# A change to a kernel

A Trainium2 kernel in raw Bass. Each change is traced through the code before it is run; then its result is given, and at the end why.

## The inputs

The reference program's inputs, by name, type and shape:

~~~text
x: float32 [8, 100, 256]
ctx_2048: float32 [8, 1444, 256]
mask_BxSxS2_ff0: float32 [8, 100, 1444]
mask_BxS2_bk0: bool [8, 1444]
L0_xattn_decay: float32 []
L0_xattn_W_in: float32 [256, 256]
L0_xattn_b_in: float32 [256]
L0_xattn_W_out: float32 [256, 256]
L0_xattn_b_out: float32 [256]
L0_xattn_gamma: float32 [256]
L0_xattn_beta: float32 [256]
L0_ffn_gate_weight: float32 [16, 256]
L0_ffn_gate_up_weights: float32 [16, 352, 256]
L0_ffn_down_weights: float32 [16, 256, 176]
L0_ffn_shared_gate_up: float32 [704, 256]
L0_ffn_shared_down: float32 [256, 352]
L1_ffn_gate_weight: float32 [8, 256]
L1_ffn_gate_lora_A: float32 [16, 256]
L1_ffn_gate_lora_B: float32 [8, 16]
L1_ffn_gate_up_proj: float32 [8, 256, 256]
L1_ffn_down_proj: float32 [8, 128, 256]
L1_ffn_gup_lora_A: float32 [8, 16, 256]
L1_ffn_gup_lora_B: float32 [8, 256, 16]
L1_ffn_down_lora_A: float32 [8, 16, 128]
L1_ffn_down_lora_B: float32 [8, 256, 16]
L2_xattn_Wq: float32 [256, 256]
L2_xattn_bq: float32 [256]
L2_xattn_Wk: float32 [256, 256]
L2_xattn_bk: float32 [256]
L2_xattn_Wv: float32 [256, 256]
L2_xattn_bv: float32 [256]
L2_ffn_gate_weight: float32 [32, 256]
L2_ffn_gate_up_proj: float32 [32, 192, 256]
L2_ffn_down_proj: float32 [32, 256, 96]
L2_ffn_similarity: float32 [32, 32]
L3_ffn_Wr: float32 [32, 256]
L3_ffn_U: float32 [32, 256, 16]
L3_ffn_V: float32 [32, 16, 256]
L3_ffn_attr: float32 [32, 32]
L3_ffn_Wa: float32 [1, 32]
~~~

## The kernel

This version passes the check below. Parts that the changes do not touch are left out, as marked.

~~~python
from contextlib import ExitStack
import numpy as np
import concourse.bass as bass
from concourse import mybir
F32 = mybir.dt.float32
BF16 = mybir.dt.bfloat16
U32 = mybir.dt.uint32
U8 = mybir.dt.uint8
ACT = mybir.ActivationFunctionType
ALU = mybir.AluOpType
AX = mybir.AxisListType
B, Q, D, T = 8, 100, 256, 1444
TOK = B * Q
DM = D // 128
HT = TOK // 2
PAST = T - Q
HEADS, HD = 16, 16
SETS, GRP, PAD = 4, 4, 32
VW = HD + 1
LN_EPS = 1e-5
FAR = -1.0e30
FULL = PAST // 128
NCH = 12
CA = (T - FULL * 128) // 2
CB = (PAST - FULL * 128, Q)
AW = T // 3 + 1
# ... lines 27 to 29 left out
        self.name, self.E, self.K, self.C, self.shared, self.gated = name, experts, top, chunks, shared, gated
        self.rep = 128 // experts
        self.cols = DM * (2 if gated else 1) * 128
FFN0 = Ffn("l0", 16, 4, 25, shared=3)
FFN1 = Ffn("l1", 8, 2, 8)
# ... lines 35 to 39 left out
def xn_count(name, b=B):
    return NORMS.index(name) * B + b
# ... lines 42 to 45 left out
def w_count(r):
    return ROUTERS.index(r) * 2 + 2
class Chain:
    def __init__(self, eng, sem):
        self.eng, self.sem, self.n, self.base = eng, sem, 0, 0
    def add(self, ins):
        ins.then_inc(self.sem, 1)
        self.n += 1
    def wait(self):
        self.eng.wait_ge(self.sem, self.base + self.n)
    def link(self, ins):
        self.add(ins)
        self.wait()
    def enter(self, i, first, per):
        self.base = (i - first) * per
        self.n0 = self.n
# ... lines 62 to 65 left out
def build(nc, d, out):
    ctx = ExitStack()
    with ctx:
        def sb(name, shape, dt=F32):
            return ctx.enter_context(nc.sbuf_tensor("sb_" + name, shape, dt))
        sems = {}
        def sem(name):
            if name not in sems:
                sems[name] = ctx.enter_context(nc.semaphore(name))
            return sems[name]
        x = sb("x", [Q, B, D])
        xn = sb("xn", [Q, B, D])
        xnT = sb("xnT", [128, DM, TOK])
        yT = sb("yT", [128, DM, TOK])
        ident = sb("ident", [128, 128])
        flip = sb("flip", [128, 128])
        identb = sb("identb", [Q, Q], BF16)
# ... lines 83 to 88 left out
        rstd = sb("rstd", [Q, B])
        wgu = [sb(f"wgu{i}", [128, FFN0.cols]) for i in range(2)]
# ... lines 91 to 146 stand in the diff
        first = ar(6440, B * 16, Q).rearrange("p (b j i) -> p b j i", b=B, j=4)
# ... lines 148 to 150 left out
        moved = ar(6700, B * 4, Q).rearrange("p (b j) -> p b j", b=B)
# ... lines 152 to 165 stand in the diff
        vn2 = [ar(5776 + 3072 * i, 3072).rearrange("p (c d) -> p c d", c=NCH) for i in range(2)]
        bias = [ar(11920 + T * i, T, Q) for i in range(2)]
# ... lines 168 to 178 left out
        ssum = ar(26772, 1, Q)
# ... lines 180 to 185 stand in the diff
                sp.dma_start(dst, src, **kw).then_inc(sem(name), 16)
            load("in_x", x[:, :, :], d["x"].rearrange("b q d -> q b d"))
# ... lines 188 to 194 stand in the diff
            load("in_l0w", bout_b, d["b_out"].partition_broadcast(Q))
            load("in_l0w", gam_b, d["gamma"].partition_broadcast(Q))
# ... lines 197 to 209 stand in the diff
            load("in_lora", bdn, d["dnB"])
            load("in_lora", glA, d["glA"])
# ... lines 212 to 215 left out
            sp.wait_ge(sem("zeroed"), 4)
            for e in range(8):
                s = slice(16 * e, 16 * e + 16)
                load("in_blk", bblk[s, :, :].rearrange("p c (g n) -> p c g n", g=2)[:, :, :, s],
                     d["gupB"][e].rearrange("r c g f -> r c g f"))
# ... lines 221 to 229 stand in the diff
                        k = c % 2
                    if not isinstance(c, int) or c >= 2:
                        sp.wait_ge(sem(f.name + "_gu_done"), 2 * c - 2)
                    sp.dma_start(wgu[k][:, 0:f.cols], gu(c)).then_inc(sem(f"{f.name}_wgu{k}"), 16)
                    if not isinstance(c, int) or c >= 2:
                        sp.wait_ge(sem(f.name + "_down_done"), 2 * c - 2)
                    sp.dma_start(wd[k][:, :], dn(c)).then_inc(sem(f"{f.name}_wd{k}"), 16)
                head = 3 if f.C % 2 else 2
                for c in range(head):
                    chunk(c, None)
                if f.C - head > 2:
                    with sp.Fori(0, (f.C - head) // 2) as i:
                        c = i * 2 + head
                        chunk(c, head % 2)
                        chunk(c + 1, (head + 1) % 2)
                else:
                    for c in range(head, f.C):
                        chunk(c, None)
            def dram_chunks(name):
# ... lines 249 to 274 stand in the diff
                    .then_inc(sem(f"{name}_in{k}"), 16)
                sp.dma_start(vn2[k][:, 0:FULL, :], d["ctx"][bass.ds(b, 1), 0:FULL * 128, :]
                             .rearrange("a (c p) d -> p (a c) d", p=128)).then_inc(sem(f"{name}_in{k}"), 16)
                at = FULL * 128
# ... lines 279 to 288 left out
            sp.wait_ge(sem("w_ready"), w_count("l1r"))
# ... lines 290 to 297 left out
            sp.wait_ge(sem("w_ready"), w_count("l2r"))
# ... lines 299 to 309 left out
        def _(pool):
            ch = Chain(pool, sem("pool_own"))
            def wait_register(name, value):
                pool.wait_ge(sem(name), value)
                pool.sem_inc(sem("pool_turns"), 1)
            pool.memset(mhalf[:, :], -0.5).then_inc(sem("mhalf_set"), 1)
            pool.memset(bblk[:, :, :], 0.0).then_inc(sem("zeroed"), 1)
# ... lines 317 to 324 stand in the diff
            pool.affine_select(out=farb[:, :], in_=farb[:, :], pattern=[[-1, Q]], compare_op=ALU.is_ge, fill=FAR,
                               base=0, channel_multiplier=1).then_inc(sem("far_ready"), 1)
            def norm(name):
                pool.wait_ge(sem("stat"), NORMS.index(name) + 1)
                ch.link(pool.tensor_scalar(rstd[:, :], mv[:, :, 1], LN_EPS, None, ALU.add))
# ... lines 330 to 355 stand in the diff
                    wait_register("l1_out", b + 1)
                n = 128 if c < FULL else CA
                pool.tensor_copy(vaug[k][0:n, c, :, 0:HD], vnat[0:n, c, :].rearrange("p (h v) -> p h v", h=HEADS))\
                    .then_inc(sem("l1_vaug"), 1)
                if c == NCH - 1:
                    pool.wait_ge(sem("l1_vaug"), b * NCH + NCH)
                    pool.sem_inc(sem("l1_vfree"), 1)
            def masks(b, nk):
                for h in range(HEADS):
                    wait_register("l1_exp", (b * HEADS + h) * 4 + 8)
                    tail = pr[h % 2][0:CA, FULL:NCH, :]
                    pool.affine_select(out=tail, in_=tail, pattern=[[-CA, 2], [1, Q]], compare_op=ALU.is_ge, fill=0.0,
# ... lines 368 to 378 stand in the diff
                masks(b, 1)
# ... lines 380 to 401 left out
        @block.scalar
# ... lines 403 to 409 stand in the diff
                for j in range(2):
# ... lines 411 to 420 left out
                        .then_inc(sem("w_ready"), 1)
            def ffn(f):
# ... lines 423 to 425 left out
                if f.gated:
                    head = 3 if f.C % 2 else 2
# ... lines 428 to 433 left out
                for m in range(DM):
                    act.wait_ge(sem(f.name + "_down_done"), 2 * f.C)
# ... lines 436 to 479 stand in the diff
            transposed("n5")
            def single(name):
                act.sem_inc(sem(name + "_pt"), 3)
                def body(b, k):
                    act.wait_ge(sem(name + "_max"), b + 1)
                    act.activation(pb[k], sc, ACT.Exp, bias=nmx, accum_out=ssum).then_inc(sem(name + "_exp"), 1)
# ... lines 486 to 512 left out
        @block.tensor
# ... lines 514 to 531 stand in the diff
                if c >= 2:
                    pe.wait_ge(sem("merged"), 2 * (c - 1))
# ... lines 534 to 537 left out
                last.then_inc(sem("lora"), 1)
# ... lines 539 to 559 stand in the diff
                for m in range(DM):
# ... lines 561 to 564 left out
                    pe.wait_ge(sem("xn"), xn_count(name, b + 1))
# ... lines 566 to 589 left out
            def ffn(f):
                nm = f.name
                def gu(c, k, hf):
# ... lines 593 to 597 left out
                    for w in range(2 if f.gated else 1):
                        for m in range(DM):
                            at = (m * 2 + w) * 128 if f.gated else m * 128
# ... lines 601 to 618 left out
                head = 3 if f.C % 2 else 2
                for c in range(head):
                    chunk(c, c % 2, c - 1 if c else None, (c - 1) % 2, c == 1)
                if f.C - head > 2:
                    with pe.Fori(0, (f.C - head) // 2) as i:
                        k0 = head % 2
                        c = i * 2 + head
                        n0 = i + (head // 2 + 1)
# ... lines 627 to 633 left out
                for b in range(B):
# ... lines 635 to 637 left out
                    if b % 2:
                        last.then_inc(sem(nm + "_back"), 1)
            transposes("n2")
            router("n2", "l0", FFN0, 0)
# ... lines 642 to 715 stand in the diff
            ffn(FFN1)
# ... lines 717 to 734 left out
            def single(name, new):
# ... lines 736 to 748 left out
                def values(b, k):
                    pe.wait_ge(sem(name + "_p"), b + 1)
                    at = 0
# ... lines 752 to 783 left out
            pe.wait_ge(sem("w_ready"), w_count("l2r"))
# ... lines 785 to 790 left out
            pe.wait_ge(sem("w_ready"), w_count("l3r"))
# ... lines 792 to 796 left out
        def _(dve):
            ch = Chain(dve, sem("dve_own"))
# ... lines 799 to 817 stand in the diff
            for c in range(FFN1.C):
                dve.wait_ge(sem("lora"), c + 1)
                k = 2 + 2 * (c % 2)
                dve.scalar_tensor_tensor(mgu[:, c, :], ps[:, k, :], 2.0, mgu[:, c, :], ALU.mult, ALU.add).then_inc(sem("merged"), 1)
                dve.scalar_tensor_tensor(mdn[:, c, :], ps[:, k + 1, 0:D], 2.0, mdn[:, c, :], ALU.mult, ALU.add).then_inc(sem("merged"), 1)
# ... lines 823 to 843 left out
            def norm(name, src=x):
                stats(name, src)
                for b in range(B):
                    dve.tensor_scalar(xn[:, b, :], src[:, b, :], mv[:, b, 0:1], rstd[:, b:b + 1], ALU.subtract, ALU.mult)\
# ... lines 848 to 860 stand in the diff
            dve.wait_ge(sem("xn"), xn_count("n0"))
            for j in range(4):
                add(dve.tensor_tensor(xn[:, 2 * j:2 * j + 2, :], xn[:, 2 * j:2 * j + 2, :], ps[0:Q, j, :].rearrange("q (b d) -> q b d", b=2), ALU.add))
            ch.wait()
            link(dve.tensor_tensor(xn[:, :, :], xn[:, :, :], bc(bout_b.unsqueeze(1), [Q, B, D]), ALU.add))
            norm("n1", xn)
            dve.wait_ge(sem("xn"), xn_count("n1"))
# ... lines 868 to 870 left out
            def router(r, f):
# ... lines 872 to 882 left out
                src = v3(rl) if r == "l3r" else v3(rp)
# ... lines 884 to 941 left out
                dve.wait_ge(sem("w_ready"), w_count(r))
# ... lines 943 to 948 left out
            def ffn(f):
                nm = f.name
# ... lines 951 to 962 left out
                head = 3 if f.C % 2 else 2
                if f.C - head <= 2:
                    head = f.C
# ... lines 966 to 977 left out
                for j in range(4):
# ... lines 979 to 983 left out
                    else:
# ... lines 985 to 1003 stand in the diff
                    .then_inc(sem("l1_ofree"), 1)
# ... lines 1005 to 1023 stand in the diff
            norm("n4")
# ... lines 1025 to 1099 left out
        per, f = 128 // experts, f2 // 2
# ... lines 1101 to 1116 left out
    ctx = a["ctx_2048"]
# ... lines 1118 to 1148 left out
~~~

## The check

Each version is built for the chip and then run in the instruction-level simulator with its race detector on. The run must end, and the outputs must be finite and agree with the reference within bounds. A version can fail by a data race, a semaphore race, a deadlock, NaN or inf, wrong values, a read of memory that it has not written, or a refusal by the build. The simulator fills memory that was never written with NaN and refuses most reads of bytes that still belong to an earlier tile. The race detector takes semaphore waits and drains, with what follows from them, as order. Queue order serves between TensorE's matmuls and transposes, except in the row-tile case below; on another engine it does not order a compute instruction's write after an earlier compute instruction's read, whatever the distance. It also counts as data races, when nothing orders them, two engines on one PSUM bank and 32-partition quadrant, reads included; two matmuls from different row tiles of one tiling mode into one bank and quadrant; and two Pool instructions in which different Q7 cores both read or both write the same 16 partitions, the cores being counted from each operand's start partition. A wait on an engine's compute instruction covers its earlier compute instructions. Most reads of SBUF or PSUM bytes last written under another tensor's name are refused, padding included.

## Change 1, to the kernel above

~~~diff
--- before.py
+++ after.py
@@ -91,56 +91,59 @@
         wd = [sb(f"wd{i}", [128, D]) for i in range(2)]
         sg = [sb(f"sg{i}", [128, HT]) for i in range(2)]
         hb = [sb(f"hb{i}", [128, HT]) for i in range(2)]
-        mgu = sb("mgu", [128, FFN1.C, FFN1.cols])
-        mdn = sb("mdn", [128, FFN1.C, D])
         gate = {0: sb("gate0", [128, DM, 16]), 1: sb("gate1", [128, DM, 8]),
                 2: sb("gate2", [128, DM, 32]), 3: sb("gate3", [128, DM, 32])}
         awcol = sb("awcol", [128, 1])
         awmat = sb("awmat", [128, 128])
         simb = sb("simb", [128, 128])
-        arena = sb("arena", [128, 29400])
+        arena = sb("arena", [128, 38912])
+        parts = nc.dram_tensor("parts", (3, B, D, T), BF16).ap()
+        merged_gu = nc.dram_tensor("merged_gu", (FFN1.C, 128, FFN1.cols), F32).ap()
+        merged_dn = nc.dram_tensor("merged_dn", (FFN1.C, 128, D), F32).ap()
         def ar(at, n, p=128):
             return arena[0:p, at:at + n]
         ps = ctx.enter_context(nc.psum_tensor("ps", [128, 8, 512], F32))
-        nat = [ar(3072 * i, 3072).rearrange("p (c d) -> p c d", c=NCH) for i in range(3)]
-        crow = ar(9300, T, 1)
-        krow = ar(10800, T, 1)
-        orow = ar(12300, T, 1)
-        ccol = ar(13800, NCH)
-        dk = ar(13846, 2, 1)
-        cflip = ar(13820, NCH)
-        csum = ar(13840, 2)
-        wkv = ar(13850, DM * B).rearrange("p (m b) -> p m b", m=DM)
-        s1 = ar(13870, DM * B).rearrange("p (m b) -> p m b", m=DM)
-        s1r = ar(13900, DM * B * Q).rearrange("p (m b q) -> p m b q", m=DM, b=B)
-        winT = ar(15600, DM * D).rearrange("p (m e) -> p m e", m=DM)
-        woutT = ar(16200, DM * D).rearrange("p (m e) -> p m e", m=DM)
-        bin_c = ar(16800, DM)
-        bout_b = ar(16810, D, Q)
-        gam_b = ar(17070, D, Q)
-        bet_b = ar(17330, D, Q)
-        ones1 = ar(17600, 128)
-        agup = ar(17800, D)
-        bblk = ar(18060, 2048).rearrange("p (c n) -> p c n", c=FFN1.C)
-        adn = ar(20110, 1024).rearrange("p (c n) -> p c n", c=FFN1.C)
-        bdn = ar(21140, D)
-        glA = ar(21400, D, 16)
-        glB = ar(21660, 8, 16)
-        sim1 = ar(21700, 32, 32)
-        attr_r = ar(21740, 32)
-        wa_b = ar(21780, 32)
-        aw_t = ar(21820, 32)
-        rl = ar(22000, B * 32, Q)
-        rp = ar(22260, B * 32, Q)
-        rmx = ar(22520, B, Q)
-        rsum = ar(22530, B, Q)
-        v8 = ar(22540, B * 8, Q).rearrange("p (b k) -> p b k", b=B)
-        i8 = ar(22610, B * 8, Q).bitcast(U32).rearrange("p (b k) -> p b k", b=B)
-        if8 = ar(22680, B * 8, Q).rearrange("p (b k) -> p b k", b=B)
-        rw = ar(22750, B * 32, Q)
-        rsel = ar(23010, B * 32, Q)
-        wrep = ar(23270, B * 128, Q).rearrange("p (b n) -> p b n", b=B)
-        rtmp = ar(24300, B * 128, Q)
+        ct = [ar(1444 * i, T) for i in range(3)]
+        part = [ar(4332 + 2166 * i, 2166).bitcast(BF16).rearrange("p (t k) -> p t k", t=3) for i in range(3)]
+        rest = [ar(10830 + 1444 * i, T) for i in range(2)]
+        crow = ar(13718, T)
+        krow = ar(15162, T)
+        orow = ar(16606, T)
+        prod = ar(18050, T)
+        dk = ar(19850, 2)
+        csum = ar(19840, 2)
+        wkv = ar(19850, DM * B).rearrange("p (m b) -> p m b", m=DM)
+        s1 = ar(19870, DM * B).rearrange("p (m b) -> p m b", m=DM)
+        s1r = ar(19900, DM * B * Q).rearrange("p (m b q) -> p m b q", m=DM, b=B)
+        winT = ar(21600, DM * D).rearrange("p (m e) -> p m e", m=DM)
+        woutT = ar(22200, DM * D).rearrange("p (m e) -> p m e", m=DM)
+        bin_c = ar(22800, DM)
+        bout_b = ar(22810, D, Q)
+        gam_b = ar(23070, D, Q)
+        bet_b = ar(23330, D, Q)
+        ones1 = ar(23600, 128)
+        agup = ar(23800, D)
+        bblk = ar(24060, 2048).rearrange("p (c n) -> p c n", c=FFN1.C)
+        adn = ar(26110, 1024).rearrange("p (c n) -> p c n", c=FFN1.C)
+        bdn = ar(27140, D)
+        glA = ar(27400, D, 16)
+        glB = ar(27660, 8, 16)
+        sim1 = ar(27700, 32, 32)
+        attr_r = ar(27740, 32)
+        wa_b = ar(27780, 32)
+        aw_t = ar(27820, 32)
+        mgu = ar(31000, FFN1.C * FFN1.cols).rearrange("p (c n) -> p c n", c=FFN1.C)
+        mdn = ar(31000 + FFN1.C * FFN1.cols, FFN1.C * D).rearrange("p (c n) -> p c n", c=FFN1.C)
+        rl = ar(28000, B * 32, Q)
+        rp = ar(28260, B * 32, Q)
+        rmx = ar(28520, B, Q)
+        rsum = ar(28530, B, Q)
+        v8 = ar(28540, B * 8, Q).rearrange("p (b k) -> p b k", b=B)
+        i8 = ar(28610, B * 8, Q).bitcast(U32).rearrange("p (b k) -> p b k", b=B)
+        if8 = ar(28680, B * 8, Q).rearrange("p (b k) -> p b k", b=B)
+        rw = ar(28750, B * 32, Q)
+        rsel = ar(29010, B * 32, Q)
+        wrep = ar(29270, B * 128, Q).rearrange("p (b n) -> p b n", b=B)
         oh = ar(0, B * 8 * 32, Q)
         cand = ar(2100, B * 16 * 32, Q)
         pick = ar(6300, B * 16, Q).rearrange("p (b j i) -> p b j i", b=B, j=4)
@@ -152,14 +155,15 @@
         w8 = ar(6740, B * 8, Q).rearrange("p (b k) -> p b k", b=B)
         secT = ar(6810, TOK)
         scand = ar(7700, B * 128, Q)
-        kpad = [ar(5776 * i, 5776).rearrange("p (s k) -> p s k", s=SETS) for i in range(2)]
-        khi = [ar(11552 + 2888 * i, 2888).bitcast(BF16).rearrange("p (s k) -> p s k", s=SETS) for i in range(2)]
-        vnat = ar(17328, 3072).rearrange("p (c d) -> p c d", c=NCH)
-        vaug = [ar(20400 + 3264 * i, 3264).rearrange("p (c h v) -> p c h v", c=NCH, h=HEADS) for i in range(2)]
-        pr = [ar(26928 + 1200 * i, 1200).rearrange("p (c q) -> p c q", c=NCH) for i in range(2)]
-        xq = [sb(f"xq{i}", [Q, SETS, GRP, PAD]) for i in range(2)]
-        qa = [sb(f"qa{i}", [128, SETS, Q], BF16) for i in range(2)]
-        qb = [sb(f"qb{i}", [128, SETS, Q]) for i in range(2)]
+        kstk = [ar(11552 * i, 11552).bitcast(BF16).rearrange("p (h k) -> p h k", h=HEADS) for i in range(2)]
+        vnat = ar(23104, 3072).rearrange("p (c d) -> p c d", c=NCH)
+        vaug = [ar(26176 + 3264 * i, 3264).rearrange("p (c h v) -> p c h v", c=NCH, h=HEADS) for i in range(2)]
+        pr = [ar(32704 + 1200 * i, 1200).rearrange("p (c q) -> p c q", c=NCH) for i in range(2)]
+        qs = [ar(35104 + 800 * i, 800).bitcast(BF16).rearrange("p (h q) -> p h q", h=HEADS) for i in range(2)]
+        xs = [ar(36704 + 768 * i, 768, Q).bitcast(BF16).rearrange("p (h t r) -> p h t r", h=HEADS, t=6) for i in range(2)]
+        xr = ar(38240, D, Q).rearrange("p (h r) -> p h r", h=HEADS)
+        nm = [ar(38496 + 8 * i, 8, Q).bitcast(BF16) for i in range(2)]
+        ot = ar(38512, SETS * Q)
         den = sb("den", [Q, HEADS])
         att = sb("att", [Q, HEADS, HD])
         ctT = [ar(2888 * i, 2888).rearrange("p (m k) -> p m k", m=DM) for i in range(2)]
@@ -180,6 +184,19 @@
         rsm = ar(26774, 1, Q)
         anym = [ar(26776 + 2 * i, 1, Q) for i in range(2)]
         block = ctx.enter_context(nc.Block())
+        def v_load(eng, b):
+            eng.dma_start(vnat[:, 0:FULL, :], d["ctx"][bass.ds(b, 1), 0:FULL * 128, :]
+                          .rearrange("a (c p) d -> p (a c) d", p=128)).then_inc(sem("in_vnat"), 16)
+            eng.dma_start(vnat[0:CA, FULL:NCH, :], d["ctx"][bass.ds(b, 1), FULL * 128:T, :]
+                          .rearrange("a (c p) d -> p (a c) d", p=CA)).then_inc(sem("in_vnat"), 16)
+        def stack_loads(eng, b, k, s):
+            h = slice(GRP * s, GRP * s + GRP)
+            at = 0
+            for n in (3, 2, 1):
+                for t in range(n):
+                    src = parts[t, bass.ds(b, 1), GRP * HD * s:GRP * HD * (s + 1), :].rearrange("a (h r) k -> (a r) h k", r=HD)
+                    eng.dma_start(kstk[k][at:at + HD, h, :], src).then_inc(sem(f"in_stk{k}{s}"), 16)
+                    at += HD
         @block.sync
         def _(sp):
             def load(name, dst, src, **kw):
@@ -188,7 +205,7 @@
             load("in_const", ident[:, :], d["ident"])
             load("in_const", flip[:, :], d["flip"])
             load("in_const", iota[:, :], d["iota"].partition_broadcast(Q))
-            load("in_decay", dk[0:1, 0:1], d["decay"])
+            load("in_decay", dk[:, 0:1], d["decay"].partition_broadcast(128))
             load("in_l0w", winT, d["winT"].rearrange("(m p) e -> p m e", p=128))
             load("in_l0w", woutT, d["woutT"].rearrange("(m p) e -> p m e", p=128))
             load("in_l0w", bin_c, d["b_in"])
@@ -197,13 +214,10 @@
             load("in_l0w", bet_b, d["beta"].partition_broadcast(Q))
             for n in range(4):
                 load("in_gate", gate[n][:, :, :], d[f"gate{n}T"].rearrange("(m p) e -> p m e", p=128))
-            def nat_load(b):
-                head = T - 11 * 128
-                sp.dma_start(nat[b % 3][:, 0:11, :], d["ctx"][b, head:T, :].rearrange("(c p) d -> p c d", p=128))\
-                    .then_inc(sem(f"in_nat{b % 3}"), 16)
-                sp.dma_start(nat[b % 3][0:head, 11, :], d["ctx"][b, 0:head, :]).then_inc(sem(f"in_nat{b % 3}"), 16)
-            for b in range(3):
-                nat_load(b)
+            def ct_load(u):
+                sp.dma_start(ct[u % 3], d["ctxT"][u // DM, (u % DM) * 128:(u % DM) * 128 + 128, :]).then_inc(sem(f"in_ct{u % 3}"), 16)
+            for u in range(3):
+                ct_load(u)
             load("in_lora", mgu[:, :, :], d["l1_gu"].rearrange("c p n -> p c n"))
             load("in_lora", mdn[:, :, :], d["l1_dn"].rearrange("c p n -> p c n"))
             load("in_lora", agup, d["gupA"])
@@ -221,9 +235,16 @@
                 load("in_blk", adn[s, :, s], d["dnA"][e])
             for j in range(4):
                 load("in_blk", simb[32 * j:32 * j + 32, 32 * j:32 * j + 32], d["sim"])
-            for b in range(3, B):
-                sp.wait_ge(sem("nat_used"), b - 2)
-                nat_load(b)
+            for u in range(DM * B):
+                sp.wait_ge(sem("kl_done"), u + 1)
+                sp.dma_start(parts[:, u // DM, (u % DM) * 128:(u % DM) * 128 + 128, :].rearrange("t p k -> p t k"), part[u % 3])\
+                    .then_inc(sem(f"parts_out{u % 3}"), 16)
+                if u + 3 < DM * B:
+                    sp.wait_ge(sem("rest_done"), u + 1)
+                    ct_load(u + 3)
+            sp.wait_ge(sem("merged"), 2 * FFN1.C)
+            sp.dma_start(merged_gu.rearrange("c p n -> p c n"), mgu).then_inc(sem("merged_out"), 16)
+            sp.dma_start(merged_dn.rearrange("c p n -> p c n"), mdn).then_inc(sem("merged_out"), 16)
             def ffn_loads(f, gu, dn):
                 def chunk(c, k):
                     if k is None:
@@ -249,26 +270,21 @@
                 return (lambda c: d[name + "_gu"][bass.ds(c, 1), :, :].rearrange("a p n -> p (a n)"),
                         lambda c: d[name + "_dn"][bass.ds(c, 1), :, :].rearrange("a p n -> p (a n)"))
             ffn_loads(FFN0, *dram_chunks("l0"))
-            sp.wait_ge(sem("w_ready"), w_count("l0"))
-            sp.wait_ge(sem("pad_ones"), 2)
-            def l1_loads(b, k):
-                sp.wait_ge(sem("l1_out"), b + 1)
-                for g in range(GRP):
-                    sp.dma_start(kpad[k][32 * g:32 * g + HD, :, :],
-                                 d["ctxT"][bass.ds(b, 1), :, :].rearrange("a (s g r) k -> g (a r) s k", s=SETS, g=GRP)[g])\
-                        .then_inc(sem(f"in_kpad{k}"), 16)
-                sp.wait_ge(sem("l1_vfree"), b + 1)
-                sp.dma_start(vnat[:, 0:FULL, :], d["ctx"][bass.ds(b, 1), 0:FULL * 128, :]
-                             .rearrange("a (c p) d -> p (a c) d", p=128)).then_inc(sem("in_vnat"), 16)
-                sp.dma_start(vnat[0:CA, FULL:NCH, :], d["ctx"][bass.ds(b, 1), FULL * 128:T, :]
-                             .rearrange("a (c p) d -> p (a c) d", p=CA)).then_inc(sem("in_vnat"), 16)
-            with sp.Fori(0, B // 2) as i:
-                b = i * 2
-                l1_loads(b, 0)
-                l1_loads(b + 1, 1)
-            sp.wait_ge(sem("merged"), 2 * FFN1.C)
-            ffn_loads(FFN1, lambda c: mgu[:, bass.ds(c, 1), :].rearrange("p a n -> p (a n)"),
-                      lambda c: mdn[:, bass.ds(c, 1), :].rearrange("p a n -> p (a n)"))
+            sp.wait_ge(sem("l1_vfree"), 1)
+            v_load(sp, 1)
+            with sp.Fori(0, (B - 2) // 2) as i:
+                for k in range(2):
+                    b = i * 2 + (k + 2)
+                    sp.wait_ge(sem("l1_vfree"), b)
+                    sp.sem_inc(sem("sp_turns"), 1)
+                    v_load(sp, b)
+                    for s in range(SETS):
+                        sp.wait_ge(sem("l1_sc"), b * (3 * HEADS) + 3 * GRP * (s + 1))
+                        sp.sem_inc(sem("sp_turns"), 1)
+                        stack_loads(sp, b, k, s)
+            sp.wait_ge(sem("merged_out"), 32)
+            ffn_loads(FFN1, lambda c: merged_gu[bass.ds(c, 1), :, :].rearrange("a p n -> p (a n)"),
+                      lambda c: merged_dn[bass.ds(c, 1), :, :].rearrange("a p n -> p (a n)"))
             def single_loads(name, b, k, masked):
                 sp.wait_ge(sem(name + "_o"), b + 1)
                 sp.dma_start(ctT[k][:, :, :], d["ctxT"][bass.ds(b, 1), :, :].rearrange("a (m p) k -> p (a m) k", p=128))\
@@ -317,8 +333,6 @@
             pool.memset(adn[:, :, :], 0.0).then_inc(sem("zeroed"), 1)
             pool.memset(simb[:, :], 0.0).then_inc(sem("zeroed"), 1)
             pool.memset(ones1, 1.0).then_inc(sem("zeroed"), 1)
-            for k in range(2):
-                pool.memset(xq[k][:, :, :, :], 0.0).then_inc(sem("xq_zero"), 1)
             pool.wait_ge(sem("in_const"), 48)
             ch.link(pool.tensor_copy(identb[:, :], ident[0:Q, 0:Q]))
             ch.link(pool.memset(farb[:, :], 0.0))
@@ -330,26 +344,18 @@
                 pool.tensor_tensor(rstd[:, :], rstd[:, :], mhalf[:, :], ALU.pow).then_inc(sem("rstd"), 1)
                 pool.wait_ge(sem("rstd"), NORMS.index(name) + 1)
             pool.wait_ge(sem("mhalf_set"), 1)
-            norm("n0")
-            norm("n1")
-            norm("n2")
-            norm("n3")
-            pool.wait_ge(sem("w_ready"), w_count("l0"))
-            for k in range(2):
-                for g in range(GRP):
-                    ch.link(pool.memset(kpad[k][32 * g:32 * g + VW, :, :], 1.0))
-                pool.memset(vaug[k][:, :, :, HD], 1.0).then_inc(sem("pad_ones"), 1)
-            pool.wait_ge(sem("pad_ones"), 2)
-            pool.wait_ge(sem("xn"), xn_count("n3"))
-            pool.wait_ge(sem("xq_zero"), 2)
             def prepare_queries(b, k):
-                pool.wait_ge(sem("l1_q"), b * 2 + 1)
-                for g in range(GRP):
-                    pool.dma_start(khi[k][32 * g:32 * g + HD, :, :],
-                                   d["ctxT"][bass.ds(b, 1), :, :].rearrange("a (s g r) k -> g (a r) s k", s=SETS, g=GRP)[g])\
-                        .then_inc(sem(f"in_khi{k}"), 16)
-                pool.tensor_copy(xq[k][:, :, :, 0:HD], xn[:, bass.ds(b, 1), :]
-                                 .rearrange("q a (s g r) -> q (a s) g r", s=SETS, g=GRP)).then_inc(sem("l1_xq"), 1)
+                pool.wait_ge(sem("l1_q"), b * 6 + 3)
+                src = xn[:, bass.ds(b, 1), :].rearrange("q a (h r) -> q (a h) r", h=HEADS)
+                at = 0 if isinstance(b, int) else b
+                pool.tensor_copy(xs[k][:, :, 0:3, :], src.unsqueeze(2).broadcast_to([Q, HEADS, 3, HD])).then_inc(sem("l1_xs"), 1)
+                wait_register("l1_xs", b * 4 + 1)
+                pool.tensor_tensor(xr, src, xs[k][:, :, 0, :], ALU.subtract).then_inc(sem("l1_xs"), 1)
+                wait_register("l1_xs", b * 4 + 2)
+                pool.tensor_copy(xs[k][:, :, 3:5, :], xr.unsqueeze(2).broadcast_to([Q, HEADS, 2, HD])).then_inc(sem("l1_xs"), 1)
+                wait_register("l1_xs", b * 4 + 3)
+                pool.tensor_tensor(xs[k][:, :, 5, :], xr, xs[k][:, :, 3, :], ALU.subtract).then_inc(sem("l1_xs"), 1)
+                wait_register("l1_xs", b * 4 + 4)
             def copy_values(b, k, c):
                 if c == 0:
                     wait_register("in_vnat", b * 32 + 32)
@@ -368,11 +374,29 @@
                                        base=PAST - FULL * 128, channel_multiplier=-1).then_inc(sem("l1_masked"), 1)
                     if nk is not None and h < NCH:
                         copy_values(b + 1, nk, h)
-            pool.sem_inc(sem("l1_vfree"), 1)
+            for u in range(DM * B):
+                pool.wait_ge(sem("km_done"), u + 1)
+                pool.tensor_tensor(part[u % 3][:, 2, :], rest[u % 2], part[u % 3][:, 1, :], ALU.subtract).then_inc(sem("kl_done"), 1)
+            norm("n0")
+            norm("n1")
+            norm("n2")
+            pool.wait_ge(sem("w_ready"), w_count("l0"))
+            for n in range(3):
+                pool.wait_ge(sem(f"parts_out{n}"), 16 * ((DM * B + 2 - n) // 3))
+            pool.wait_ge(sem("merged_out"), 32)
+            for k in range(2):
+                pool.memset(kstk[k][96:97, :, :], 1.0).then_inc(sem("stack_ones"), 1)
+                pool.wait_ge(sem("stack_ones"), k + 1)
+            for k in range(2):
+                pool.memset(vaug[k][:, :, :, HD], 1.0).then_inc(sem("value_ones"), 1)
+                pool.wait_ge(sem("value_ones"), k + 1)
+            pool.wait_ge(sem("in_vnat"), 32)
+            for c in range(NCH):
+                copy_values(0, 0, c)
+            norm("n3")
+            pool.wait_ge(sem("xn"), xn_count("n3"))
             prepare_queries(0, 0)
             prepare_queries(1, 1)
-            for c in range(NCH):
-                copy_values(0, 0, c)
             with pool.Fori(0, (B - 2) // 2) as i:
                 b = i * 2
                 prepare_queries(b + 2, 0)
@@ -403,7 +427,18 @@
         def _(act):
             ch = Chain(act, sem("act_own"))
             act.wait_ge(sem("in_decay"), 16)
-            act.activation(dk[0:1, 1:2], dk[0:1, 0:1], ACT.Sigmoid).then_inc(sem("decayed"), 1)
+            act.activation(dk[:, 1:2], dk[:, 0:1], ACT.Sigmoid).then_inc(sem("decayed"), 1)
+            act.sem_inc(sem("l1_exp"), 4)
+            act.sem_inc(sem("l1_q"), 13)
+            for u in range(DM * B + 1):
+                if u < DM * B:
+                    act.wait_ge(sem(f"in_ct{u % 3}"), 16 * (u // 3 + 1))
+                    if u >= 3:
+                        act.wait_ge(sem(f"parts_out{u % 3}"), 16 * (u // 3))
+                    act.activation(part[u % 3][:, 0, :], ct[u % 3], ACT.Copy).then_inc(sem("kh_done"), 1)
+                if u:
+                    act.wait_ge(sem("rest_done"), u)
+                    act.activation(part[(u - 1) % 3][:, 1, :], rest[(u - 1) % 2], ACT.Copy).then_inc(sem("km_done"), 1)
             act.wait_ge(sem("aw_dot"), 1)
             act.activation(awcol[:, :], aw_t[:, 0:1], ACT.Sigmoid).then_inc(sem("aw_sig"), 1)
             def transposed(name, dst=xnT):
@@ -436,44 +471,54 @@
                     act.activation(yT[:, m, 0:HT], ps[:, 4 + 2 * m, 0:HT], ACT.Copy).then_inc(sem(f.name + "_yT"), 1)
             transposed("n2")
             router("l0", FFN0)
+            act.wait_ge(sem("w_ready"), w_count("l0"))
+            for n in range(3):
+                act.wait_ge(sem(f"parts_out{n}"), 16 * ((DM * B + 2 - n) // 3))
+            act.wait_ge(sem("merged_out"), 32)
+            v_load(act, 0)
+            for k in range(2):
+                for s in range(SETS):
+                    stack_loads(act, k, k, s)
             ffn(FFN0)
-            def l1_queries(b, k, dst, name):
-                act.wait_ge(sem("l1_" + name + "_tr"), b + 1)
-                act.activation(dst[k][:, :, :], ps[:, 7, 0:SETS * Q].rearrange("p (s q) -> p s q", s=SETS), ACT.Copy)\
-                    .then_inc(sem("l1_q"), 1)
-            def l1_exps(b):
+            def query_copies(b, k):
+                for n in range(2):
+                    act.wait_ge(sem("l1_qtr"), b * 2 + (n + 1))
+                    act.activation(qs[k][0:96, 8 * n:8 * n + 8, :],
+                                   ps[0:96, 7, :].bitcast(BF16)[:, 0:8 * Q].rearrange("p (h q) -> p h q", h=8), ACT.Copy)\
+                        .then_inc(sem("l1_q"), 1)
+            def max_copy(b, k, s):
+                act.wait_ge(sem("l1_mtr"), b * SETS + (s + 1))
+                act.activation(qs[k][96:97, GRP * s:GRP * s + GRP, :],
+                               ps[96:97, 7, 0:GRP * Q].rearrange("p (h q) -> p h q", h=GRP), ACT.Copy).then_inc(sem("l1_q"), 1)
+            def exps(b, h):
+                n = b * HEADS + h
+                act.wait_ge(sem("l1_pv"), n + 1)
+                for j in range(3):
+                    act.wait_ge(sem("l1_sc"), n * 3 + (j + 1 + 6 * HEADS))
+                    for c0, c1, rows in (((0, 4, 128),), ((4, 8, 128),), ((8, 10, 128), (10, 12, CA)))[j]:
+                        act.activation(pr[h % 2][0:rows, c0:c1, :],
+                                       ps[0:rows, 3 + j, (c0 - 4 * j) * Q:(c1 - 4 * j) * Q].rearrange("p (c q) -> p c q", q=Q),
+                                       ACT.Exp, scale=HD ** -0.5).then_inc(sem("l1_exp"), 1)
+            def batch(b, k, ahead):
+                if ahead:
+                    query_copies(b + 1, 1 - k)
                 for h in range(HEADS):
-                    n = b * HEADS + h
-                    act.wait_ge(sem("l1_pv"), n + 1)
-                    for j in range(3):
-                        act.wait_ge(sem("l1_sc"), n * 3 + (j + 1))
-                        if j < 2:
-                            act.activation(pr[h % 2][:, 4 * j:4 * j + 4, :],
-                                           ps[:, 3 + j, 0:4 * Q].rearrange("p (c q) -> p c q", c=4), ACT.Exp, scale=HD ** -0.5)\
-                                .then_inc(sem("l1_exp"), 1)
-                        else:
-                            act.activation(pr[h % 2][:, 8:10, :],
-                                           ps[:, 5, 0:2 * Q].rearrange("p (c q) -> p c q", c=2), ACT.Exp, scale=HD ** -0.5)\
-                                .then_inc(sem("l1_exp"), 1)
-                            act.activation(pr[h % 2][0:CA, 10:12, :],
-                                           ps[0:CA, 5, 2 * Q:4 * Q].rearrange("p (c q) -> p c q", c=2), ACT.Exp, scale=HD ** -0.5)\
-                                .then_inc(sem("l1_exp"), 1)
-            act.sem_inc(sem("l1_exp"), 4)
-            act.sem_inc(sem("l1_q"), 3)
-            l1_queries(0, 0, qa, "qa")
-            l1_queries(0, 0, qb, "qb")
+                    if ahead and h and h % GRP == 0:
+                        max_copy(b + 1, 1 - k, h // GRP - 1)
+                    exps(b, h)
+                act.wait_ge(sem("l1_pv"), b * HEADS + (HEADS + 2))
+                for g in range(GRP):
+                    act.activation(ot[32 * g:32 * g + VW, :], ps[32 * g:32 * g + VW, 6, 0:SETS * Q], ACT.Copy).then_inc(sem("l1_ot"), 1)
+                if ahead:
+                    max_copy(b + 1, 1 - k, SETS - 1)
+            query_copies(0, 0)
+            for s in range(SETS):
+                max_copy(0, 0, s)
             with act.Fori(0, (B - 2) // 2) as i:
-                b = i * 2
-                l1_queries(b + 1, 1, qa, "qa")
-                l1_exps(b)
-                l1_queries(b + 1, 1, qb, "qb")
-                l1_queries(b + 2, 0, qa, "qa")
-                l1_exps(b + 1)
-                l1_queries(b + 2, 0, qb, "qb")
-            l1_queries(B - 1, 1, qa, "qa")
-            l1_exps(B - 2)
-            l1_queries(B - 1, 1, qb, "qb")
-            l1_exps(B - 1)
+                batch(i * 2, 0, True)
+                batch(i * 2 + 1, 1, True)
+            batch(B - 2, 0, True)
+            batch(B - 1, 1, False)
             transposed("n4")
             router("l1r", FFN1)
             ffn(FFN1)
@@ -514,18 +559,8 @@
         def _(pe):
             def mm(o, l, r, start, stop, **kw):
                 return pe.matmul(o, l, r, start=start, stop=stop, **kw)
-            pe.wait_ge(sem("c_row"), 1)
             pe.wait_ge(sem("zeroed"), 4)
-            for c in range(NCH):
-                n = 128 if c < 11 else T - 11 * 128
-                at = 10 - c if c < 11 else c
-                last = mm(ps[0:n, 0, at:at + 1], crow[0:1, c * 128:c * 128 + n], ones1[0:1, 0:1], True, True)
-            last.then_inc(sem("c_col"), 1)
             pe.wait_ge(sem("in_const"), 48)
-            pe.wait_ge(sem("c_col_sb"), 2)
-            n = T - 11 * 128
-            mm(ps[:, 1, 0:11], flip[:, :], ccol[:, 0:11], True, True)
-            mm(ps[0:n, 1, 11:12], flip[0:n, 128 - n:128], ccol[0:n, 11:12], True, True).then_inc(sem("c_flip"), 1)
             pe.wait_ge(sem("in_lora"), 9 * 16)
             pe.wait_ge(sem("in_blk"), 20 * 16)
             for c in range(FFN1.C):
@@ -539,21 +574,11 @@
             for m in range(DM):
                 last = mm(ps[:, 6, m * 8:m * 8 + 8], glA[:, m * 128:m * 128 + 128], glB, True, True)
             last.then_inc(sem("lora_gate"), 1)
-            pe.wait_ge(sem("c_ready"), 1)
-            mm(ps[:, 1, 32:33], ones1[:, :], csum[:, 0:1], True, True).then_inc(sem("csum_ready"), 1)
-            for b in range(B):
-                pe.wait_ge(sem(f"in_nat{b % 3}"), 32 * (b // 3 + 1))
-                for m in range(DM):
-                    for c in range(NCH):
-                        n = 128 if c < 11 else T - 11 * 128
-                        last = mm(ps[:, 7, m * B + b:m * B + b + 1], nat[b % 3][0:n, c, m * 128:m * 128 + 128],
-                                  cflip[0:n, c:c + 1], c == 0, c == NCH - 1)
-                last.then_inc(sem("nat_used"), 1)
             pe.wait_ge(sem("wkv_ready"), 1)
             pe.wait_ge(sem("in_l0w"), 96)
             for e in range(DM):
                 for m in range(DM):
-                    last = mm(ps[:, 6, 64 + e * B:64 + e * B + B], winT[:, m, e * 128:e * 128 + 128], wkv[:, m, :], m == 0, m == DM - 1)
+                    last = mm(ps[:, 7, e * B:(e + 1) * B], winT[:, m, e * 128:e * 128 + 128], wkv[:, m, :], m == 0, m == DM - 1)
             last.then_inc(sem("s1_done"), 1)
             pe.wait_ge(sem("s1_ready"), 2)
             for b in range(B):
@@ -642,74 +667,95 @@
             pe.wait_ge(sem("w_ready"), w_count("l0"))
             ffn(FFN0)
             pe.wait_ge(sem("far_ready"), 1)
-            def q_turn(b, k, name):
-                if name == "qa":
-                    pe.wait_ge(sem("l1_xq"), b + 1)
-                else:
-                    pe.wait_ge(sem("l1_amax"), b * HEADS + (HEADS + 1))
-                pe.wait_ge(sem("l1_q"), b * 2 + (3 if name == "qa" else 4))
-                for s in range(SETS):
-                    last = pe.transpose(ps[:, 7, s * Q:(s + 1) * Q], xq[k][:, s, :, :].rearrange("q g r -> q (g r)"), ident[0:Q, 0:Q])
-                last.then_inc(sem(f"l1_{name}_tr"), 1)
+            def query_turns(b, k):
+                pe.wait_ge(sem("l1_xs"), b * 4 + 4)
+                for n in range(2):
+                    pe.wait_ge(sem("l1_q"), b * 6 + (n + 13))
+                    for h in range(8):
+                        last = pe.transpose(ps[0:96, 7, :].bitcast(BF16)[:, h * Q:(h + 1) * Q],
+                                            xs[k][:, 8 * n + h, :, :].rearrange("q t r -> q (t r)"), identb[:, :])
+                    last.then_inc(sem("l1_qtr"), 1)
+            def max_turn(b, k, s):
+                pe.wait_ge(sem("l1_amax"), b * HEADS + (GRP * (s + 1) + 1))
+                pe.wait_ge(sem("l1_q"), b * 6 + (s + 15))
+                for g in range(GRP):
+                    h = GRP * s + g
+                    last = mm(ps[96:97, 7, g * Q:(g + 1) * Q], nm[k][:, h:h + 1], identb[:, :], True, True)
+                last.then_inc(sem("l1_mtr"), 1)
             def a_head(b, k, h):
-                s, g = h // GRP, h % GRP
+                if h % GRP == 0:
+                    s = h // GRP
+                    pe.wait_ge(sem(f"in_stk{k}{s}"), 96 * (b // 2 + 1) if isinstance(b, int) else b[1])
+                b = b if isinstance(b, int) else b[0]
                 pe.wait_ge(sem("l1_amax"), b * HEADS + (h + 1))
                 for j, a in enumerate(A0):
-                    last = mm(ps[0:Q, j, 0:AW], qa[k][32 * g:32 * g + HD, s, :], khi[k][32 * g:32 * g + HD, s, a:a + AW],
-                              True, True)
+                    last = mm(ps[0:Q, j, 0:AW], qs[k][0:96, h, :], kstk[k][0:96, h, a:a + AW], True, True)
                 last = mm(ps[0:Q, 2, AW - Q:AW], identb[:, :], farb[:, :], False, True, skip_group_check=True)
                 last.then_inc(sem("l1_a"), 1)
             def chunk_keys(c):
                 return (c * 128, 128) if c < FULL else (FULL * 128 + CA * (c - FULL), CA)
             def b_scores(b, k, h):
-                s, g = h // GRP, h % GRP
+                if h % GRP == 0:
+                    pe.wait_ge(sem("l1_q"), b * 6 + (h // GRP + 16))
                 for j in range(3):
                     pe.wait_ge(sem("l1_exp"), (b * HEADS + h) * 4 + (1, 2, 4)[j])
                     for c in range(4 * j, 4 * j + 4):
                         at, n = chunk_keys(c)
-                        last = mm(ps[0:n, 3 + j, (c % 4) * Q:(c % 4) * Q + Q], kpad[k][32 * g:32 * g + VW, s, at:at + n],
-                                  qb[k][32 * g:32 * g + VW, s, :], True, True)
+                        last = mm(ps[0:n, 3 + j, (c % 4) * Q:(c % 4) * Q + Q], kstk[k][0:97, h, at:at + n],
+                                  qs[k][0:97, h, :], True, True)
                     last.then_inc(sem("l1_sc"), 1)
             def b_values(b, k, h):
-                n0 = b * HEADS + (h + 1)
-                pe.wait_ge(sem("l1_masked"), n0)
+                s, g = h // GRP, h % GRP
+                pe.wait_ge(sem("l1_masked"), b * HEADS + (h + 1))
                 if h == 0:
                     pe.wait_ge(sem("l1_ofree"), b + 1)
+                    pe.wait_ge(sem("l1_vaug"), b * NCH + NCH)
                 for c in range(NCH):
                     n = 128 if c < FULL else CA
-                    last = mm(ps[0:Q, 6, h * VW:(h + 1) * VW], pr[h % 2][0:n, c, :], vaug[k][0:n, c, h, :], c == 0, c == NCH - 1)
+                    last = mm(ps[32 * g:32 * g + VW, 6, s * Q:(s + 1) * Q], vaug[k][0:n, c, h, :], pr[h % 2][0:n, c, :],
+                              c == 0, c == NCH - 1)
                 last.then_inc(sem("l1_pv"), 1)
-            def b_start(b, k, n):
-                pe.wait_ge(sem("l1_q"), b * 2 + 5)
-                pe.wait_ge(sem(f"in_kpad{k}"), n * 64)
-                pe.wait_ge(sem("l1_vaug"), b * NCH + NCH)
-            def a_start(b, k, n):
-                q_turn(b, k, "qa")
-                pe.wait_ge(sem("l1_q"), b * 2 + 4)
-                pe.wait_ge(sem(f"in_khi{k}"), n * 64)
-            def both(b, k, n, na):
+            def out_turn(b):
+                pe.wait_ge(sem("l1_ot"), b * GRP + GRP)
+                pe.sem_inc(sem("pe_turns"), 1)
+                for h in range(HEADS):
+                    s, g = h // GRP, h % GRP
+                    rows = slice(32 * g, 32 * g + VW)
+                    last = pe.transpose(ps[0:Q, 6, h * VW:(h + 1) * VW], ot[rows, s * Q:(s + 1) * Q], ident[rows, 32 * g:32 * g + VW])
+                last.then_inc(sem("l1_oT"), 1)
+            def both(b, k, na, before=True):
                 if na is not None:
-                    a_start(b + 1, 1 - k, na)
-                b_start(b, k, n)
+                    query_turns(b + 1, 1 - k)
+                    pe.wait_ge(sem("l1_q"), b * 6 + 21)
                 for h in range(HEADS):
+                    if na is not None and h and h % GRP == 0:
+                        max_turn(b + 1, 1 - k, h // GRP - 1)
                     b_scores(b, k, h)
                     if na is not None:
-                        a_head(b + 1, 1 - k, h)
+                        a_head(b + 1 if isinstance(b, int) else (b + 1, na), 1 - k, h)
+                    if h == 0 and before:
+                        out_turn(b - 1)
                     if h:
                         b_values(b, k, h - 1)
                 b_values(b, k, HEADS - 1)
                 if na is not None:
-                    q_turn(b + 1, 1 - k, "qb")
+                    max_turn(b + 1, 1 - k, SETS - 1)
             pe.sem_inc(sem("l1_pv"), 2)
-            a_start(0, 0, 1)
+            pe.sem_inc(sem("l1_sc"), 6 * HEADS)
+            query_turns(0, 0)
+            pe.wait_ge(sem("l1_q"), 15)
             for h in range(HEADS):
                 a_head(0, 0, h)
-            q_turn(0, 0, "qb")
-            with pe.Fori(0, (B - 2) // 2) as i:
-                both(i * 2, 0, i + 1, i + 1)
-                both(i * 2 + 1, 1, i + 1, i + 2)
-            both(B - 2, 0, B // 2, B // 2)
-            both(B - 1, 1, B // 2, None)
+                if h % GRP == GRP - 1:
+                    max_turn(0, 0, h // GRP)
+            both(0, 0, 1, before=False)
+            both(1, 1, 1)
+            with pe.Fori(1, (B - 2) // 2) as i:
+                both(i * 2, 0, (i + 1) * 96)
+                both(i * 2 + 1, 1, (i + 2) * 96)
+            both(B - 2, 0, 1)
+            both(B - 1, 1, None)
+            out_turn(B - 1)
             transposes("n4")
             router("n4", "l1r", FFN1, 1)
             pe.wait_ge(sem("w_ready"), w_count("l1r"))
@@ -799,19 +845,24 @@
             link, add = ch.link, ch.add
             def bc(ap, shape):
                 return ap.broadcast_to(shape)
+            dve.sem_inc(sem("l1_ofree"), 1)
+            dve.sem_inc(sem("l1_amax"), 1)
+            dve.sem_inc(sem("l1_out"), 2)
             dve.wait_ge(sem("decayed"), 1)
             link(dve.memset(orow, 1.0))
-            add(dve.memset(cflip, 0.0))
-            link(dve.tensor_scalar(krow, orow, dk[0:1, 1:2], None, ALU.mult))
-            dve.tensor_tensor_scan(crow, krow, orow, 0.0, ALU.mult, ALU.add).then_inc(sem("c_row"), 1)
-            dve.wait_ge(sem("c_col"), 1)
-            n = T - 11 * 128
-            dve.tensor_copy(ccol[:, 0:11], ps[:, 0, 0:11]).then_inc(sem("c_col_sb"), 1)
-            dve.tensor_copy(ccol[0:n, 11:12], ps[0:n, 0, 11:12]).then_inc(sem("c_col_sb"), 1)
-            dve.wait_ge(sem("c_flip"), 1)
-            add(dve.tensor_scalar(cflip[:, 0:11], ps[:, 1, 0:11], 1.0 / T, None, ALU.mult))
-            link(dve.tensor_scalar(cflip[0:n, 11:12], ps[0:n, 1, 11:12], 1.0 / T, None, ALU.mult))
-            dve.tensor_reduce(csum[:, 0:1], cflip, AX.X, ALU.add).then_inc(sem("c_ready"), 1)
+            link(dve.tensor_scalar(krow, orow, dk[:, 1:2], None, ALU.mult))
+            link(dve.tensor_tensor_scan(crow[:, ::-1], krow, orow, 0.0, ALU.mult, ALU.add))
+            link(dve.tensor_reduce(csum[:, 0:1], crow, AX.X, ALU.add))
+            for u in range(DM * B):
+                dve.wait_ge(sem(f"in_ct{u % 3}"), 16 * (u // 3 + 1))
+                add(dve.tensor_tensor_reduce(out=prod, in0=ct[u % 3], in1=crow, scale=1.0 / T, scalar=0.0, op0=ALU.mult, op1=ALU.add,
+                                             accum_out=wkv[:, u % DM, u // DM:u // DM + 1]))
+                dve.wait_ge(sem("kh_done"), u + 1)
+                if u >= 2:
+                    dve.wait_ge(sem("kl_done"), u - 1)
+                ch.wait()
+                dve.tensor_tensor(rest[u % 2], ct[u % 3], part[u % 3][:, 0, :], ALU.subtract).then_inc(sem("rest_done"), 1)
+            dve.engine_nop().then_inc(sem("wkv_ready"), 1)
             dve.wait_ge(sem("in_lora"), 9 * 16)
             link(dve.tensor_tensor(aw_t, attr_r, wa_b, ALU.mult))
             dve.tensor_reduce(aw_t[:, 0:1], aw_t, AX.X, ALU.add).then_inc(sem("aw_dot"), 1)
@@ -848,13 +899,10 @@
                         .then_inc(sem("xn"), 1)
             dve.wait_ge(sem("in_x"), 16)
             norm("n0")
-            dve.wait_ge(sem("nat_used"), B)
-            dve.tensor_copy(wkv, ps[:, 7, 0:DM * B].rearrange("p (m b) -> p m b", m=DM)).then_inc(sem("wkv_ready"), 1)
             dve.wait_ge(sem("s1_done"), 1)
-            dve.wait_ge(sem("csum_ready"), 1)
             for m in range(DM):
-                link(dve.tensor_scalar(csum[:, 1:2], ps[:, 1, 32:33], bin_c[:, m:m + 1], None, ALU.mult))
-                link(dve.tensor_scalar(s1[:, m, :], ps[:, 6, 64 + m * B:64 + m * B + B], csum[:, 1:2], None, ALU.add))
+                link(dve.tensor_scalar(csum[:, 1:2], csum[:, 0:1], bin_c[:, m:m + 1], 1.0 / T, ALU.mult, ALU.mult))
+                link(dve.tensor_scalar(s1[:, m, :], ps[:, 7, m * B:(m + 1) * B], csum[:, 1:2], None, ALU.add))
             for m in range(DM):
                 dve.tensor_copy(s1r[:, m, :, :], bc(s1[:, m, :].unsqueeze(2), [128, B, Q])).then_inc(sem("s1_ready"), 1)
             dve.wait_ge(sem("summed"), 1)
@@ -985,19 +1033,13 @@
                         add(ins)
                 ch.wait()
             norm("n2")
+            for n in range(3):
+                dve.wait_ge(sem(f"parts_out{n}"), 16 * ((DM * B + 2 - n) // 3))
             router("l0", FFN0)
             ffn(FFN0)
             norm("n3")
-            def l1_a(b, k):
-                for h in range(HEADS):
-                    s, g = h // GRP, h % GRP
-                    dve.wait_ge(sem("l1_a"), b * HEADS + (h + 1))
-                    if h == 0:
-                        dve.wait_ge(sem("l1_q"), b * 2 + 4)
-                    dve.tensor_reduce(xq[k][:, s, g, HD:HD + 1], ps[0:Q, 0:3, 0:AW], AX.XY, ALU.max, negate=True)\
-                        .then_inc(sem("l1_amax"), 1)
             def l1_o(b):
-                dve.wait_ge(sem("l1_pv"), b * HEADS + (HEADS + 2))
+                dve.wait_ge(sem("l1_oT"), b + 1)
                 o = ps[0:Q, 6, 0:HEADS * VW].rearrange("q (h v) -> q h v", h=HEADS)
                 link(dve.reciprocal(den[:, :], o[:, :, HD]))
                 dve.tensor_tensor(att[:, :, :], o[:, :, 0:HD], bc(den[:, :].unsqueeze(2), [Q, HEADS, HD]), ALU.mult)\
@@ -1005,19 +1047,20 @@
                 dve.wait_ge(sem("l1_ofree"), b + 2)
                 xb = x[:, bass.ds(b, 1), :].rearrange("q a d -> q (a d)")
                 dve.tensor_tensor(xb, xb, att[:, :, :].rearrange("q h v -> q (h v)"), ALU.add).then_inc(sem("l1_out"), 1)
-            dve.sem_inc(sem("l1_ofree"), 1)
-            dve.sem_inc(sem("l1_amax"), 1)
-            dve.sem_inc(sem("l1_out"), 2)
-            l1_a(0, 0)
-            with dve.Fori(0, (B - 2) // 2) as i:
-                b = i * 2
-                ch.enter(i, 0, 2)
-                l1_a(b + 1, 1)
-                l1_o(b)
-                l1_a(b + 2, 0)
-                l1_o(b + 1)
+            def l1_a(b, k, before=True):
+                for h in range(HEADS):
+                    dve.wait_ge(sem("l1_a"), b * HEADS + (h + 1))
+                    dve.tensor_reduce(nm[k][:, h:h + 1], ps[0:Q, 0:3, 0:AW], AX.XY, ALU.max, negate=True)\
+                        .then_inc(sem("l1_amax"), 1)
+                    if h == 0 and before:
+                        l1_o(b - 2)
+            l1_a(0, 0, before=False)
+            l1_a(1, 1, before=False)
+            with dve.Fori(1, B // 2) as i:
+                ch.enter(i, 1, 2)
+                l1_a(i * 2, 0)
+                l1_a(i * 2 + 1, 1)
                 ch.leave(B // 2 - 1, 2)
-            l1_a(B - 1, 1)
             l1_o(B - 2)
             l1_o(B - 1)
             dve.wait_ge(sem("l1_out"), B + 2)
~~~

### Trace

1. Hunks, in order.
- H1: `mgu`, `mdn` move into `arena` (38912 words). New DRAM `parts`, `merged_gu`, `merged_dn`. New `ct`, `part`, `rest`, `prod`. `dk` at 19850 with 128 partitions; offsets shifted by 6000; `rtmp` removed.
- H2: `kstk`, `qs`, `xs`, `xr`, `nm`, `ot` replace `kpad`, `khi`, `xq`, `qa`, `qb`.
- H3: helpers `v_load` (`in_vnat`) and `stack_loads` (`in_stk{k}{s}`).
- H4, H5: `dk` broadcast load; `ct_load` on `in_ct*`.
- H6: `parts` stores (`kl_done`, `rest_done`, `parts_out*`); `merged_out` stores.
- H7: SP loop on `l1_vfree`, `l1_sc`.
- H8 to H10: Pool loses `xq_zero`; new `prepare_queries`, third split term, `stack_ones`, `value_ones`.
- H11, H12: ACT split copies, first loads, `query_copies`, `max_copy`, `exps`, `ot` copies from bank 6.
- H13, H14: PE decay matmuls removed; `s1` product moves to bank 7.
- H15: PE `query_turns`, `max_turn`, `out_turn`; `b_values` writes bank 6 transposed.
- H16 to H19: DVE reversed scan, `tensor_tensor_reduce` into `wkv`, `rest`, new `l1_a`/`l1_o` order.

2. Space. The arena grows by 9512 words, 38048 bytes. Removed: `mgu` 8×`FFN1.cols`, `mdn` 2048 words, `xq` 1024, `qa` 400, `qb` 800. `ps[:, k, :]` is added to `mgu[:, c, :]`, so cols = 512 and `mgu` is 4096 words. Removed total 8368 words; net growth 1144 words, about 4.6 KB. The total cannot be formed, since lines 83 to 88 are left out. Arena ends: `ot` 38512+400 = 38912, `mdn` 35096+2048 = 37144, both inside.

3. Does `dk` collide with `wkv`? `dk = ar(19850, 2)` and `wkv = ar(19850, DM * B)` share words 19850 and 19851. `dk[:, 0]` is `wkv[:, 0, 0]`, written at u=0; `dk[:, 1]` is `wkv[:, 0, 1]`, written at u=2. ACT reads `dk[:, 0:1]` and increments `decayed`; DVE waits `decayed` ≥ 1. DVE's read of `dk[:, 1:2]` is `link(...)`ed before the loop. Both writes follow both reads through waits, and the bytes carry one tensor name, `arena`. The overlap is harmless.

4. Split pipeline, three slots of `ct`/`part`, two of `rest`.
- ACT u=3 writes `part[0][:, 0]` after `parts_out0` ≥ 16, the store of u=0, which waited `kl_done` ≥ 1.
- DVE u=2 writes `rest[0]` after `kl_done` ≥ 1; Pool's u=0 waited `km_done` ≥ 1, so ACT's read of `rest[0]` is covered too.
- `ct_load(3)` waits `rest_done` ≥ 1, which follows `kh_done` and `ch.wait()` on the reduce.
- `prod` is rewritten each trip after `ch.wait()`.
- Final counts: u=0,3,…,15 gives 6 stores, 96 = 16·(18//3); the others 5, 80 = 16·(17//3), 16·(16//3).
- `engine_nop().then_inc(wkv_ready)` comes after the last `ch.wait()`, so all `wkv` writes are complete. No cycle appears: `kl_done` u needs `km_done` u+1, which needs `rest_done` u+1, which needs `kh_done` u+1 and work of earlier units.

5. Bank 7 for the `s1` product. DVE reads it after `s1_done` ≥ 1. The `lora_gate` result stays in bank 6 and no longer shares a bank with it. Ordered.

6. `l1_q` counts. Preset 13; each batch adds 2 + 4 = 6. `query_turns(0)` waits 13 then 14, `max_turn(0, s)` waits 15+s, `b_scores(0)` waits 16 to 19, `query_turns(1)` waits 19, 20, then 21. All match the ACT order. `prepare_queries(2, 0)` waits 15, meaning both copies of batch 0 are done and `xs[0]` is free. `b`=0 and 1 wait 3 and 9, below the preset. `nm[k]` is rewritten by `l1_a(b+2)` after `l1_a` counts that follow `max_turn(b)` on TensorE.

7. `l1_sc` and stack reloads. Preset 96. SP for b=2, s=0 waits 96+12 = 108, heads 0 to 3 of batch 0 scored; `kstk[0]` heads 0 to 3 are free. For b=7, s=3: 336+48 = 384 = 96+288, batches 0 to 5 done. Six DMAs give 96 per load. `a_head` integer waits: b=1 96, b=2 192, b=7 384; loop i=1 gives b=3 192 and b=4 288. These agree. The wait on `stack_ones` reaches PE through `l1_xs`, as `prepare_queries` follows it on Pool.

8. Bank 6 cycle. `b_values(b, 0)` waits `l1_ofree` ≥ b+1, which needs `l1_o(b-1)`, run in `l1_a(b+1)` at h=0 after `out_turn(b-1)`, issued just before. ACT's `ot` copies wait `l1_pv` ≥ 16b+18, all 16 heads. `ot` rewrite for batch b+1 follows `l1_pv` counts issued after `out_turn(b)`. No deadlock. Two groups in one quadrant of bank 6 run one after another; by the Trainium skill, "PSUM — Partial Sum Buffer", `first_mm` clears bits and not data, so finished sums survive.

9. Do the transposes in `out_turn` come from different row tiles into one bank?
`rows = slice(32 * g, 32 * g + VW)` and `pe.transpose(ps[0:Q, 6, h * VW:(h + 1) * VW], ot[rows, ...], ident[rows, ...])`.
- h=0: g=0, operands start at partition 0, 17 rows, output partitions 0 to 99, columns 0 to 16.
- h=1: g=1, operands at partition 32, output partitions 0 to 99, columns 17 to 33.
- h=2, 3: partitions 64, 96; h=4 returns to 0.
The Trainium skill, "TensorE: Matmul & The Clock Gate", says a transpose is a matmul and the row tile follows the operands' start partition. So h=0 and h=1 are row tiles 0 and 32 with the same size, 17×100, writing bank 6 in all four quadrants. The only waits are `l1_ot` before the loop and `l1_oT` after the last transpose; nothing stands between h and h+1. The PSUM page of the Trainium skill says different row tiles may not access one bank at once and software must synchronise them, disjoint columns included. Queue order does not serve here. The pair h=0, h=1 of `out_turn(0)`, inside `both(1, 1, 1)`, is a race on every schedule.

10. Other matmuls. `b_values` operands start at partition 0 and differ only in column tile. `a_head`, `b_scores`, `max_turn` and `query_turns` all start at partition 0. In bank 7, `max_copy` reads partition 96 and `query_copies` partitions 0 to 95, all on ACT, gated by `l1_q` against PE. No row-tile pair arises in these.

11. Remaining places. `v_load(act, 0)` and the first `stack_loads` overwrite the early arena after `w_ready`, `parts_out*` and `merged_out`; `kstk[1]` reaches word 23104 and `vnat` covers `agup`, `bblk`, all read before layer 0 routing. `pool.sem_inc(l1_vfree)` is removed, so `copy_values(0, 0, 11)` gives 1, matching SP's wait of 1; the wait `l1_out` ≥ 1 in `copy_values(0, 0, 0)` is met by the early preset of 2. `rtmp` is removed; whether a left-out line uses it is not printed. Router lines 872 to 882 and 884 to 941 are left out.

12. Weighing. The semaphore counts, slot reuse and the `dk`/`wkv` overlap close on printed waits. The space total and the new operand forms cannot be settled from the printed lines, so a build refusal remains possible but unshown. The one fault that follows with certainty is step 9: consecutive transposes from row tiles 0, 32, 64, 96 into bank 6 with no wait. The version is expected to fail as a data race at the first `out_turn`.

Verdict before the run: it fails with a data race (chance of passing: 8 in 100).

### Result

The version failed with a data race.

~~~text
PsumBankConflict: PSUM bank conflict (core 0): PE WRITE(ps) and the earlier PE WRITE(ps) both use PSUM bank 6, partitions 0-31, and nothing orders them: the earlier instruction is PE instruction #1011 and engine PE is only synchronized with PE instructions through #994. PSUM collision: two Tensor Engine matmuls from different row tiles (stationary operands at SBUF partitions 0 and 32, tiling mode 32x128) write the same PSUM bank quadrant (partitions 0-99 and 0-99) without ordering. The PE array runs different row tiles of one tiling mode concurrently; on trn2 this is NRT error 1004 (PSUM_COLLISION) at 4 or more fp32 columns per matmul and silently wrong sums at 1-2 columns.
Prior Instruction I-3791 :  PE Matmult out=[dt.float32@ps_set+3072:[[4096, 100], [1, 17]]] in=[dt.float32@sb_ident_set:[[128, 17], [1, 17]], dt.float32@sb_arena_set+38512:[[38912, 17], [1, 100]]] start_tensor_calc=True stop_tensor_calc=True is_transpose=True tile_size=(32, 128) tile_position=(0, 0) 
Current Instruction I-3792 :  PE Matmult out=[dt.float32@ps_set+3089:[[4096, 100], [1, 17]]] in=[dt.float32@sb_ident_set+4128:[[128, 17], [1, 17]], dt.float32@sb_arena_set+1283696:[[38912, 17], [1, 100]]] start_tensor_calc=True stop_tensor_calc=True is_transpose=True tile_size=(32, 128) tile_position=(32, 0) 
~~~

## Trying a fix

Step 9 found this fault: instructions I-3791 and I-3792 are `out_turn` heads 0 and 1, tile positions (0, 0) and (32, 0), both in bank 6. One 128-row transpose per set removes the row tiles; the patch also zeroes the gap rows of `ot` and gives `l1_o` a 32-column head pitch.

~~~diff
--- before.py
+++ after.py
@@ -335,4 +335,5 @@
             pool.memset(ones1, 1.0).then_inc(sem("zeroed"), 1)
             pool.wait_ge(sem("in_const"), 48)
+            ch.link(pool.memset(ot, 0.0))
             ch.link(pool.tensor_copy(identb[:, :], ident[0:Q, 0:Q]))
             ch.link(pool.memset(farb[:, :], 0.0))
@@ -719,8 +720,6 @@
                 pe.wait_ge(sem("l1_ot"), b * GRP + GRP)
                 pe.sem_inc(sem("pe_turns"), 1)
-                for h in range(HEADS):
-                    s, g = h // GRP, h % GRP
-                    rows = slice(32 * g, 32 * g + VW)
-                    last = pe.transpose(ps[0:Q, 6, h * VW:(h + 1) * VW], ot[rows, s * Q:(s + 1) * Q], ident[rows, 32 * g:32 * g + VW])
+                for s in range(SETS):
+                    last = pe.transpose(ps[0:Q, 6, s * 128:(s + 1) * 128], ot[:, s * Q:(s + 1) * Q], ident[:, :])
                 last.then_inc(sem("l1_oT"), 1)
             def both(b, k, na, before=True):
@@ -1041,5 +1040,5 @@
             def l1_o(b):
                 dve.wait_ge(sem("l1_oT"), b + 1)
-                o = ps[0:Q, 6, 0:HEADS * VW].rearrange("q (h v) -> q h v", h=HEADS)
+                o = ps[0:Q, 6, :].rearrange("q (h v) -> q h v", h=HEADS)
                 link(dve.reciprocal(den[:, :], o[:, :, HD]))
                 dve.tensor_tensor(att[:, :, :], o[:, :, 0:HD], bc(den[:, :].unsqueeze(2), [Q, HEADS, HD]), ALU.mult)\
~~~

All four transposes now use the full array from partition 0, and 4 × 128 columns fill bank 6 exactly. Head 4s+g starts at column 32 × (4s+g), as the new view reads. The zeroing is waited on by Pool and reaches ACT through `l1_masked` and `l1_pv`. No published count changes except Pool's own chain. The printed waits around bank 6 hold; a later fault hidden by the first stays the main risk. Chance of passing: 75 in 100.

The patched version passed the check.

The run confirms that the patched build passes; it was not run on a chip. The patch cures the fault: every `out_turn` transpose now uses one row tile, and queue order serves. Heads still go through `ot` and bank 6, so nothing of the change is given up; the price is one `pool.memset` and the gap rows in each transpose. No run left the memset out. No other printed line writes the gap rows of `ot` before the full-height transposes read them; nothing shown settles whether the check would fail that read. The printed matmuls show no other place to mend.

## Why change 1 failed

Different row tiles of one tiling mode must not write one bank and quadrant at once, and software must synchronise them. The message states this, and so does the Trainium skill, "PSUM — Partial Sum Buffer", by which a chip is harmed too (not run on a chip). Before the change, `b_values` wrote `ps[0:Q, 6, ...]` directly from operands at partition 0, so nothing had to be turned; the row-sliced score matmuls had `l1_amax` or `l1_exp` waits between heads.

The trace in hindsight. Step 9 decided it, with the right pair, bank and rule. Two details are false. Step 9: "The only waits are `l1_ot` before the loop and `l1_oT`"; `l1_oT` is an increment, so `l1_ot` is the single wait. Step 8: `l1_o(b-1)`, "run in `l1_a(b+1)`", fails for b=7, where `l1_o(B - 2)` runs after the loop. Steps 5 and 11 rested on left-out lines for other users of bank 7, the readers of the early arena and `rtmp`; the patched version passed with all of these unchanged. The failing version reached the simulator, which settles the space and build doubts of steps 2 and 12. The pass shows no second fault behind the first.

To carry over. Where new matmuls or PE transposes take operands sliced at partitions 0, 32, 64, 96, check whether any two from different row tiles of one tiling mode, with no wait between them, write the same PSUM bank and quadrant. Disjoint columns and queue order do not protect them; a semaphore wait that covers the earlier one, separate banks or quadrants, or a single row tile does.
